# Prefetching the next batch's input on the sync queue and reworking the waits that reach back to the previous trip of the batch loop

A Trainium2 kernel in raw Bass, reviewed for correctness before it was run.

## The reference

~~~python
import numpy as np
import jax
import jax.numpy as jnp
def _softmax(x, axis=-1):
    return jax.nn.softmax(x, axis=axis)
def _gelu(x):
    return jax.nn.gelu(x, approximate=True)
def _silu(x):
    return jax.nn.silu(x)
def _sigmoid(x):
    return jax.nn.sigmoid(x)
def _layernorm(x, axis=-1, eps=1e-05):
    m = jnp.mean(x, axis=axis, keepdims=True)
    v = jnp.var(x, axis=axis, keepdims=True)
    return (x - m) / jnp.sqrt(v + eps)
def _scatter_add(tgt, idx, src, axis=0):
    return tgt.at[idx].add(src)
def _segment_sum(src, seg, n):
    return jax.ops.segment_sum(src, seg, n)
kernel_name = 'mk_prb_d2_jaxref_r8_cc65b2'
def setup_inputs(seed: int=0):
    np.random.seed(seed)
    _w = jnp.asarray
    def _L0_attn_setup():
        import jax, jax.numpy as jnp
        import numpy as np
        NUM_HEADS = 16
        WINDOW = 64
        ROPE_BASE = 10000.0
        def _rotate_half(x):
            h = x.shape[-1] // 2
            return jnp.concatenate([-x[..., h:], x[..., :h]], axis=-1)
        key = jax.random.key(seed)
        ks = jax.random.split(key, 6)
        B, L, D = (2, 256, 128)
        w = 0.02
        return {'x': jax.random.normal(ks[0], (B, L, D), dtype=jnp.float32), 'Wq': jax.random.normal(ks[1], (D, D), dtype=jnp.float32) * w, 'Wk': jax.random.normal(ks[2], (D, D), dtype=jnp.float32) * w, 'Wv': jax.random.normal(ks[3], (D, D), dtype=jnp.float32) * w, 'Wo': jax.random.normal(ks[4], (D, D), dtype=jnp.float32) * w, 'biases': jax.random.normal(ks[5], (NUM_HEADS, WINDOW + 1), dtype=jnp.float32) * w, 'tau': -jnp.ones((NUM_HEADS,), dtype=jnp.float32)}
    _L0_attn_in = _L0_attn_setup()
    def _L0_ffn_setup():
        import jax, jax.numpy as jnp
        import numpy as np
        BLOCK = 16
        _GRID = jnp.array([0.0, 0.5, 1.0, 1.5, 2.0, 3.0, 4.0, 6.0], dtype=jnp.float32)
        _MID = jnp.array([0.25, 0.75, 1.25, 1.75, 2.5, 3.5, 5.0], dtype=jnp.float32)
        def fp4_quant_dequant(x):
            shape = x.shape
            xb = x.reshape(shape[:-1] + (shape[-1] // BLOCK, BLOCK))
            scale = jnp.max(jnp.abs(xb), axis=-1, keepdims=True) / 6.0
            scale = jnp.maximum(scale, jnp.float32(1e-12))
            xn = xb / scale
            idx = jnp.searchsorted(_MID, jnp.abs(xn))
            q = _GRID[idx] * jnp.sign(xn) * scale
            return q.reshape(shape)
        def fp4_linear(x, w):
            xq = fp4_quant_dequant(x)
            wq = fp4_quant_dequant(w)
            return jnp.einsum('bsk,nk->bsn', xq, wq)
        key = jax.random.key(seed)
        k1, k2, k3, k4 = jax.random.split(key, 4)
        H, I = (128, 352)
        x = jax.random.normal(k1, (4, 512, H), dtype=jnp.float32)
        w_gate = jax.random.normal(k2, (I, H), dtype=jnp.float32) * 0.02
        w_up = jax.random.normal(k3, (I, H), dtype=jnp.float32) * 0.02
        w_down = jax.random.normal(k4, (H, I), dtype=jnp.float32) * 0.02
        return {'x': x, 'w_gate': w_gate, 'w_up': w_up, 'w_down': w_down}
    _L0_ffn_in = _L0_ffn_setup()
    def _L1_attn_setup():
        import jax, jax.numpy as jnp
        import numpy as np
        DIM = 128
        HEADS = 16
        HEAD_DIM = DIM // HEADS
        SCALE = float(HEAD_DIM ** (-0.25))
        ROPE_BASE = 10000.0
        def apply_rope(x):
            B, N, H, D = x.shape
            half = D // 2
            inv_freq = 1.0 / ROPE_BASE ** (jnp.arange(half, dtype=jnp.float32) / half)
            freqs = jnp.arange(N, dtype=jnp.float32)[:, None] * inv_freq[None, :]
            cos = jnp.cos(freqs)[None, :, None, :].astype(x.dtype)
            sin = jnp.sin(freqs)[None, :, None, :].astype(x.dtype)
            x1, x2 = (x[..., :half], x[..., half:])
            return jnp.concatenate([x1 * cos - x2 * sin, x1 * sin + x2 * cos], axis=-1)
        key = jax.random.key(seed)
        k1, k2, k3 = jax.random.split(key, 3)
        x = jax.random.normal(k1, (4, 512, DIM), dtype=jnp.float32)
        w_qkv = jax.random.normal(k2, (DIM, 3 * DIM), dtype=jnp.float32) * 0.02
        w_out = jax.random.normal(k3, (DIM, DIM), dtype=jnp.float32) * 0.02
        return {'x': x, 'w_qkv': w_qkv, 'w_out': w_out}
    _L1_attn_in = _L1_attn_setup()
    def _L1_ffn_setup():
        import jax, jax.numpy as jnp
        import numpy as np
        B, S, H, I, E, K = (4, 256, 128, 344, 4, 2)
        key = jax.random.key(seed)
        ks = jax.random.split(key, 8)
        inv_h = 1.0 / np.sqrt(H)
        inv_i = 1.0 / np.sqrt(I)
        return {'x': jax.random.normal(ks[0], (B, S, H), jnp.float32), 'gate_w': jax.random.normal(ks[1], (E, H), jnp.float32) * inv_h, 'eg': jax.random.normal(ks[2], (E, I, H), jnp.float32) * inv_h, 'eu': jax.random.normal(ks[3], (E, I, H), jnp.float32) * inv_h, 'ed': jax.random.normal(ks[4], (E, H, I), jnp.float32) * inv_i, 'sg': jax.random.normal(ks[5], (I, H), jnp.float32) * inv_h, 'su': jax.random.normal(ks[6], (I, H), jnp.float32) * inv_h, 'sd': jax.random.normal(ks[7], (H, I), jnp.float32) * inv_i}
    _L1_ffn_in = _L1_ffn_setup()
    _d = {'L0_attn_x': _L0_attn_in['x'], 'L0_attn_Wq': _L0_attn_in['Wq'], 'L0_attn_Wk': _L0_attn_in['Wk'], 'L0_attn_Wv': _L0_attn_in['Wv'], 'L0_attn_Wo': _L0_attn_in['Wo'], 'L0_attn_biases': _L0_attn_in['biases'], 'L0_attn_tau': _L0_attn_in['tau'], 'L0_ffn_w_gate': _L0_ffn_in['w_gate'], 'L0_ffn_w_up': _L0_ffn_in['w_up'], 'L0_ffn_w_down': _L0_ffn_in['w_down'], 'L1_attn_w_qkv': _L1_attn_in['w_qkv'], 'L1_attn_w_out': _L1_attn_in['w_out'], 'L1_ffn_gate_w': _L1_ffn_in['gate_w'], 'L1_ffn_eg': _L1_ffn_in['eg'], 'L1_ffn_eu': _L1_ffn_in['eu'], 'L1_ffn_ed': _L1_ffn_in['ed'], 'L1_ffn_sg': _L1_ffn_in['sg'], 'L1_ffn_su': _L1_ffn_in['su'], 'L1_ffn_sd': _L1_ffn_in['sd']}
    _x0 = _d['L0_attn_x']
    _d['L0_attn_x'] = jax.random.normal(jax.random.fold_in(jax.random.key(seed), 1), (16, 512, 128), dtype=_x0.dtype)
    del _x0
    return _d
def reference(L0_attn_x, L0_attn_Wq, L0_attn_Wk, L0_attn_Wv, L0_attn_Wo, L0_attn_biases, L0_attn_tau, L0_ffn_w_gate, L0_ffn_w_up, L0_ffn_w_down, L1_attn_w_qkv, L1_attn_w_out, L1_ffn_gate_w, L1_ffn_eg, L1_ffn_eu, L1_ffn_ed, L1_ffn_sg, L1_ffn_su, L1_ffn_sd):
    def _L0_attn_ref(x, Wq, Wk, Wv, Wo, biases, tau):
        import jax, jax.numpy as jnp
        import numpy as np
        NUM_HEADS = 16
        WINDOW = 64
        ROPE_BASE = 10000.0
        def _rotate_half(x):
            h = x.shape[-1] // 2
            return jnp.concatenate([-x[..., h:], x[..., :h]], axis=-1)
        B, L, D = x.shape
        H = NUM_HEADS
        hd = D // H
        scale = hd ** (-0.5)
        def proj(W):
            return (x @ W.T).reshape(B, L, H, hd).transpose(0, 2, 1, 3)
        q, k, v = (proj(Wq), proj(Wk), proj(Wv))
        inv_freq = 1.0 / ROPE_BASE ** (jnp.arange(0, hd, 2, dtype=jnp.float32) / hd)
        t = jnp.arange(L, dtype=jnp.float32)
        freqs = t[:, None] * inv_freq[None, :]
        emb = jnp.concatenate([freqs, freqs], axis=-1)
        cos, sin = (jnp.cos(emb), jnp.sin(emb))
        q = q * cos + _rotate_half(q) * sin
        k = k * cos + _rotate_half(k) * sin
        scores = jnp.einsum('bhld,bhmd->bhlm', q, k) * scale
        idx = jnp.arange(L)
        dist = jnp.abs(idx[:, None] - idx[None, :])
        within = (dist <= WINDOW).astype(scores.dtype)
        gb = biases[:, jnp.minimum(dist, WINDOW)] * within[None]
        scores = scores + gb[None]
        causal = idx[None, :] <= idx[:, None]
        scores = jnp.where(causal[None, None], scores, -jnp.inf)
        probs = jax.nn.softmax(scores, axis=-1)
        row = jnp.arange(1, L + 1, dtype=scores.dtype)
        elastic = jax.nn.relu(probs + tau[None, :, None, None] / row[None, None, :, None])
        out = jnp.einsum('bhlm,bhmd->bhld', elastic, v)
        out = out.transpose(0, 2, 1, 3).reshape(B, L, D)
        return out @ Wo.T
    def _L0_ffn_ref(x, w_gate, w_up, w_down):
        import jax, jax.numpy as jnp
        import numpy as np
        BLOCK = 16
        _GRID = jnp.array([0.0, 0.5, 1.0, 1.5, 2.0, 3.0, 4.0, 6.0], dtype=jnp.float32)
        _MID = jnp.array([0.25, 0.75, 1.25, 1.75, 2.5, 3.5, 5.0], dtype=jnp.float32)
        def fp4_quant_dequant(x):
            shape = x.shape
            xb = x.reshape(shape[:-1] + (shape[-1] // BLOCK, BLOCK))
            scale = jnp.max(jnp.abs(xb), axis=-1, keepdims=True) / 6.0
            scale = jnp.maximum(scale, jnp.float32(1e-12))
            xn = xb / scale
            idx = jnp.searchsorted(_MID, jnp.abs(xn))
            q = _GRID[idx] * jnp.sign(xn) * scale
            return q.reshape(shape)
        def fp4_linear(x, w):
            xq = fp4_quant_dequant(x)
            wq = fp4_quant_dequant(w)
            return jnp.einsum('bsk,nk->bsn', xq, wq)
        gate = fp4_linear(x, w_gate)
        y = fp4_linear(x, w_up)
        h = jax.nn.silu(gate) * y
        return fp4_linear(h, w_down)
    def _L1_attn_ref(x, w_qkv, w_out):
        import jax, jax.numpy as jnp
        import numpy as np
        DIM = 128
        HEADS = 16
        HEAD_DIM = DIM // HEADS
        SCALE = float(HEAD_DIM ** (-0.25))
        ROPE_BASE = 10000.0
        def apply_rope(x):
            B, N, H, D = x.shape
            half = D // 2
            inv_freq = 1.0 / ROPE_BASE ** (jnp.arange(half, dtype=jnp.float32) / half)
            freqs = jnp.arange(N, dtype=jnp.float32)[:, None] * inv_freq[None, :]
            cos = jnp.cos(freqs)[None, :, None, :].astype(x.dtype)
            sin = jnp.sin(freqs)[None, :, None, :].astype(x.dtype)
            x1, x2 = (x[..., :half], x[..., half:])
            return jnp.concatenate([x1 * cos - x2 * sin, x1 * sin + x2 * cos], axis=-1)
        B, N, D = x.shape
        qkv = x @ w_qkv
        q, k, v = jnp.split(qkv, 3, axis=-1)
        q = q.reshape(B, N, HEADS, HEAD_DIM)
        k = k.reshape(B, N, HEADS, HEAD_DIM)
        v = v.reshape(B, N, HEADS, HEAD_DIM)
        q = apply_rope(q)
        k = apply_rope(k)
        q = jax.nn.elu(q * SCALE) + 1.0
        k = jax.nn.elu(k * SCALE) + 1.0
        qT = jnp.moveaxis(q, 1, 0)
        kT = jnp.moveaxis(k, 1, 0)
        vT = jnp.moveaxis(v, 1, 0)
        kv0 = jnp.zeros((B, HEADS, HEAD_DIM, HEAD_DIM), dtype=q.dtype)
        ks0 = jnp.zeros((B, HEADS, HEAD_DIM), dtype=q.dtype)
        def step(carry, qkv_t):
            kv, ks = carry
            qt, kt, vt = qkv_t
            kv = kv + jnp.einsum('bhd,bhm->bhdm', kt, vt)
            ks = ks + kt
            denom = jnp.maximum(jnp.einsum('bhd,bhd->bh', qt, ks), 1e-06)
            out_t = jnp.einsum('bhd,bhdm->bhm', qt, kv) / denom[..., None]
            return ((kv, ks), out_t)
        _, outT = jax.lax.scan(step, (kv0, ks0), (qT, kT, vT))
        out = jnp.moveaxis(outT, 0, 1).reshape(B, N, D)
        return out @ w_out
    def _L1_ffn_ref(x, gate_w, eg, eu, ed, sg, su, sd):
        import jax, jax.numpy as jnp
        import numpy as np
        B, S, H, I, E, K = (4, 256, 128, 344, 4, 2)
        xf = x.reshape(-1, x.shape[-1])
        scores = jax.nn.softmax(xf @ gate_w.T, axis=-1)
        topk_w, topk_idx = jax.lax.top_k(scores, K)
        topk_w = topk_w / (topk_w.sum(axis=-1, keepdims=True) + 1e-20)
        comb = jnp.sum(jax.nn.one_hot(topk_idx, E, dtype=x.dtype) * topk_w[..., None], axis=1)
        g = jax.nn.silu(jnp.einsum('nh,eih->eni', xf, eg))
        u = jnp.einsum('nh,eih->eni', xf, eu)
        y_exp = jnp.einsum('eni,ehi->enh', g * u, ed)
        y = jnp.einsum('enh,ne->nh', y_exp, comb)
        y = y + jax.nn.silu(xf @ sg.T) * (xf @ su.T) @ sd.T
        return y.reshape(x.shape)
    x = L0_attn_x
    xn = _layernorm(x, axis=-1)
    x = x + _L0_attn_ref(xn, L0_attn_Wq, L0_attn_Wk, L0_attn_Wv, L0_attn_Wo, L0_attn_biases, L0_attn_tau) + _L0_ffn_ref(xn, L0_ffn_w_gate, L0_ffn_w_up, L0_ffn_w_down)
    xn = _layernorm(x, axis=-1)
    x = x + _L1_attn_ref(xn, L1_attn_w_qkv, L1_attn_w_out) + _L1_ffn_ref(xn, L1_ffn_gate_w, L1_ffn_eg, L1_ffn_eu, L1_ffn_ed, L1_ffn_sg, L1_ffn_su, L1_ffn_sd)
    return x
_drawn_inputs = setup_inputs
def setup_inputs(seed=0):
    import zlib
    import numpy as np
    out = dict(_drawn_inputs(seed))
    spreads = {'L0_attn_tau': (-1.0, 0.6)}
    factors = {'L0_attn_Wq': 8.0,
     'L0_attn_Wk': 8.0,
     'L0_attn_Wv': 8.0,
     'L0_attn_Wo': 8.0,
     'L0_attn_biases': 8.0,
     'L0_ffn_w_gate': 2.964,
     'L0_ffn_w_up': 2.955,
     'L0_ffn_w_down': 2.865,
     'L1_attn_w_qkv': 8.0,
     'L1_attn_w_out': 8.0}
    for name, (base, spread) in spreads.items():
        noise = np.random.default_rng([zlib.crc32(name.encode()), seed]).standard_normal(out[name].shape)
        drawn = base * np.exp(spread * noise) if base else spread * noise
        out[name] = jnp.asarray(drawn.astype(out[name].dtype))
    for name, factor in factors.items():
        out[name] = (out[name] * factor).astype(out[name].dtype)
    return out
~~~

## The kernel before

This version passed the check below.

Parts that the change does not touch are left out, as marked.

~~~python
from contextlib import ExitStack
import numpy as np
import concourse.bass as bass
from concourse import mybir
from concourse.alu_op_type import AluOpType as ALU
ACT = mybir.ActivationFunctionType
AX_X = mybir.AxisListType.X
F32 = mybir.dt.float32
F16 = mybir.dt.float16
I32 = mybir.dt.int32
P = 128
L = 512
T = L // P
D = 128
H = 16
HD = D // H
R = 32
HG = P // R
G = H // HG
WINDOW = 64
MASKED = -60000.0
SLOT_MAX = 24
COL_ONE = HD
ROW_SUM = HD + 1
I0 = 352
I1 = 344
E = 4
NE = E + 1
CH0 = [(0, 128), (128, 128), (256, I0 - 256)]
CH1 = [(0, 128), (128, 128), (256, I1 - 256)]
FP4 = 16
BX = T * D // FP4
BH = T * I0 // FP4
BW = (6 * D + I0) // FP4
HALF_STEP = 1.5 * 2.0 ** 22
EPS = 1e-5
ELASTIC_MAX = 64.0
SC = float(HD) ** -0.25
NQKV1 = 3 * D + E
class Signal:
    def __init__(self, sem, per):
        self.sem, self.per = sem, per
    def at(self, b, k):
        return b * self.per + k
    def before(self, b):
        return b * self.per
def score_jobs():
    jobs = []
    for w in range(1, T + 1):
        n = T // w
        jobs += [(w, h, n) for h in range(0, HG, n)] if w != 3 else [(w, h, 1) for h in range(HG)]
    return jobs
JOBS_A = score_jobs()
JOBS_B = JOBS_A[::-1]
NJ = len(JOBS_A)
HEAD_AT = {NJ * (r + 1) // HG - 1: r for r in range(HG)}
def build(nc, x, wq, wk, wv, wo, bias_q, bias_k, tau, wg, wu, wd, wqkv1, wout1, eg, eu, ed,
          cos, sin, ident, flip, tri, inv_row, sel, head_mask, prefix, lower, sum_row,
          odd, out):
    NB = x.shape[0]
    OFF = [0, 512, 896, 1152]
    with ExitStack() as ctx:
        def sb(name, shape, dt=F32):
            return ctx.enter_context(nc.sbuf_tensor(name, shape, dt))
        def signal(name, per=1):
            return Signal(ctx.enter_context(nc.semaphore(name)), per)
        identf = sb("identf", [P, P])
        flipf = sb("flipf", [P, P])
        flip16 = sb("flip16", [P, P], F16)
        ident16 = sb("ident16", [P, P], F16)
        cos_t = sb("cos_t", [P, T, HD])
        sin_t = sb("sin_t", [P, T, HD])
        tri_t = sb("tri_t", [P, P])
        ones_t = sb("ones_t", [P, R])
        sel_t = sb("sel_t", [P, HG, P], F16)
        odd_row = sb("odd_row", [P, 1])
        sum_row_t = sb("sum_row_t", [P, 2])
        prefix_t = sb("prefix_t", [P, T, T])
        lower_t = sb("lower_t", [P, E, E])
        head_mask_t = sb("head_mask_t", [P, H, 9])
        bias_qs = sb("bias_qs", [P, H, 256], F16)
        bias_kh = sb("bias_kh", [P, H, 192], F16)
        bias_kl = sb("bias_kl", [P, H, 192], F16)
        tau_t = sb("tau_t", [P, G])
        tau_pos = sb("tau_pos", [P, G])
        cut_row = sb("cut_row", [P, G, L])
        minus_half = sb("minus_half", [P, T])
        eps_t = sb("eps_t", [P, T])
        zeros_t = sb("zeros_t", [P, T, H])
        wqkv0_t = sb("wqkv0_t", [P, 3 * D])
        wo_t = sb("wo_t", [P, D])
        wgq = sb("wgq", [P, 384])
        wuq = sb("wuq", [P, 384])
        wdq = sb("wdq", [P, 3, D])
        wqkv1_t = sb("wqkv1_t", [P, NQKV1])
        wout1_t = sb("wout1_t", [P, D])
        eg_t = sb("eg_t", [P, NE, I1])
        eu_t = sb("eu_t", [P, NE, I1])
        ed_t = sb("ed_t", [P, NE, 3, D])
        x_t = sb("x_t", [P, T, D])
        x1 = sb("x1", [P, T, D])
        y_t = sb("y_t", [P, T, D])
        stats = sb("stats", [P, T, 6])
        moments = sb("moments", [P, T, 2])
        rstd = sb("rstd", [P, T])
        xn = sb("xn", [P, T, D])
        xnT = sb("xnT", [P, L])
        xq = sb("xq", [P, T * D])
        xqT = sb("xqT", [P, L])
        q_step = sb("q_step", [P, BH])
# ... lines 111 to 130 left out
        sel_f = wide[:, 0:HG * P].rearrange("p (r n) -> p r n", r=HG)
        bias_f = wide[:, 512:1024].rearrange("p (a n) -> p a n", a=2)
        inv_row_t = wide[:, 1024:1536]
        lin = wide[:, 0:2048].rearrange("p (a h n) -> p a h n", a=4, h=HG)
        h1 = wide[:, 4096:7168].rearrange("p (a c n) -> p a c n", a=2, c=3)
        elu_m = wide[:, 7168:8192].rearrange("p (t n) -> p t n", t=T)
        elu_e = wide[:, 8192:9216].rearrange("p (t n) -> p t n", t=T)
        cut = sb("cut", [P, 2, L])
        cut_hi = sb("cut_hi", [P, L], F16)
        cut_2 = sb("cut_2", [P, L], F16)
        o_stack = sb("o_stack", [P, G, L])
        o_rcp = sb("o_rcp", [P, T, H])
        o_t = sb("o_t", [P, T, D])
        oT = sb("oT", [P, L])
        qT32 = cut[:, 0, :]
        nd = o_stack
        inter = sb("inter", [P, H, 9])
        total = sb("total", [P, H, 9])
        den = sb("den", [P, 2, H])
        state = sb("state", [P, 2, H, 9])
        state_d = sb("state_d", [P, H, 9])
        gl = sb("gl", [P, T, E])
        gmax = sb("gmax", [P, T])
        gs = sb("gs", [P, 4, T, E])
        gsum = sb("gsum", [P, 2, T])
        gcmp = sb("gcmp", [P, 2, T, E, E])
        comb = sb("comb", [P, T, E])
        silu1 = q_m[:, 0:2 * L].rearrange("p (a n) -> p a n", a=2)
        ps = ctx.enter_context(nc.psum_tensor("ps", [P, 8, 512], F32))
        def bank(k):
            return ps[:, k, :]
        def bank16(k):
            return ps[:, k, :].bitcast(F16)
        s_const = signal("constants_loaded")
        s_biasq = [signal("bias_q_loaded0"), signal("bias_q_loaded1")]
        s_bq_used = signal("bias_scratch_used")
        s_set = signal("setup_dve")
        s_setp = signal("setup_pool")
        s_wq = signal("weights_fp4_vector")
        s_wqp = signal("weights_fp4_pool")
        s_bh = signal("bias_high_ready")
        s_wT = signal("weights_turned")
        s_wTs = signal("weights_stored")
        x_in = signal("x_loaded", 16)
        y_out = signal("y_stored", 16)
        stats_ok = signal("stats_ready", 2 * T)
        mom_ok = signal("moments_ready", 2 * T)
        var_ok = signal("variance_ready", 2)
        rstd_ok = signal("rstd_ready", 2)
        xn_ok = signal("xn_ready", 2 * T)
        amax_ok = signal("amax_ready", 2)
        step_ok = signal("fp4_step_ready", 2)
        rcp_ok = signal("fp4_rcp_ready", 2)
        scaled_ok = signal("fp4_scaled", 2)
        pow_ok = signal("fp4_power_ready", 2)
        magic_ok = signal("fp4_magic_ready", 2)
        add_ok = signal("fp4_added", 2)
        rnd_ok = signal("fp4_rounded", 2)
        fp4_ok = signal("fp4_ready", 2)
        turned_ps = signal("turned_in_psum", 3)
        turned_ok = signal("turned_stored", 3)
        qkv_ps = signal("qkv_in_psum", 2 * T)
        prod_ok = signal("rope_products", 2 * T)
        qk_ok = signal("rope_ready", 2 * T)
        v_ok = signal("v_stored", 2 * T)
        glog_ok = signal("router_logits_stored", T)
        elum_ok = signal("elu_negative_part", T)
        elue_ok = signal("elu_exp", T)
        elu_ok = signal("elu_ready", T)
        hi_ok = signal("stack_high", 4 * T)
        lo_ok = signal("stack_low", 4 * T)
        stack_ps = signal("stack_in_psum", 2 * G)
        stack_ok = signal("stack_stored", 2 * G)
        gu_ps = signal("gate_up_in_psum", T)
        silu_ok = signal("silu_ready", T)
        hid_ok = signal("hidden_ready", T)
        vsum_ps = signal("vsum_in_psum", 2)
        vsum_ok = signal("vsum_stored", 2)
        vrest_ok = signal("vrest_ready", 2)
        vcut_ok = signal("vcut_ready", 2)
        a_ps = signal("scores_a_in_psum", G * NJ)
        max_ok = signal("row_max_ready", G * NJ)
        q2_ps = signal("q_with_max_in_psum", G)
        q2_ok = signal("q_with_max_stored", G)
        b_ps = signal("scores_b_in_psum", G * NJ)
        exp_ok = signal("exp_ready", G * NJ)
        sum_ps = signal("sums_in_psum", G)
        cut_ok = signal("cut_ready", G)
        cuthi_ok = signal("cut_high", G)
        cut2_ok = signal("cut_parts", G)
        rep_ps = signal("cut_rows_in_psum", H)
        el_ok = signal("elastic_ready", H)
        pv_ps = signal("pv_in_psum", G)
# ... lines 224 to 232 left out
        y0_ps = signal("layer0_in_psum", 1)
        x1_ok = signal("x1_ready", 1)
        q32_ps = signal("q_turned_in_psum", 1)
        q32_ok = signal("q_turned_stored", 1)
# ... lines 237 to 245 left out
        st_ok = signal("state_ready", T - 1)
        tot_ok = signal("total_ready", T)
        den_ok = signal("denominator_ready", T)
        dr_ok = signal("denominator_rcp", T)
        o1_ok = signal("o1_ready", T)
        o1_ps = signal("o1_turned_in_psum", 1)
        o1T_ok = signal("o1_turned_stored", 1)
        comb_ok = signal("router_weights_ready", 1)
        r_ok = signal("router_step", 14)
        rexp_ok = signal("router_exp", 1)
        gu1_ps = signal("expert_gate_up_in_psum", NE * 3)
        silu1_ok = signal("expert_silu", NE * 3)
        h1_ok = signal("expert_hidden", NE * 3)
        y1_ps = signal("expert_out_in_psum", NE)
        acc_ok = signal("accumulated", E * T + 1)
        def toeplitz(table, h, n):
            return bass.AP(table.tensor, h * table.shape[1], [[1, P], [1, n]])
        consts = [
            (identf[:, :], ident), (flipf[:, :], flip), (cos_t[:, :, :], cos), (sin_t[:, :, :], sin), (tri_t[:, :], tri),
            (sel_f[:, :, :], sel), (head_mask_t[:, :, :], head_mask), (prefix_t[:, :, :], prefix),
            (lower_t[:, :, :], lower), (sum_row_t[:, :], sum_row), (inv_row_t[:, :], inv_row),
            (tau_t[:, :], tau), (odd_row[:, :], odd),
            (wqkv0_t[:, 0:D], wq), (wqkv0_t[:, D:2 * D], wk), (wqkv0_t[:, 2 * D:], wv), (wo_t[:, :], wo),
            (wqkv1_t[:, :], wqkv1), (wout1_t[:, :], wout1), (eg_t[:, :, :], eg), (eu_t[:, :, :], eu),
        ]
        for c, (r0, n) in enumerate(CH1):
            consts.append((ed_t[0:n, :, c, :], ed[:, r0:r0 + n, :].rearrange("e i d -> i e d")))
        for k, w in enumerate((wg, wu)):
            for c, (r0, n) in enumerate(CH0):
                consts.append((hid[0:n, (3 * k + c) * D:(3 * k + c + 1) * D], w[r0:r0 + n, :]))
        consts.append((hid[:, 6 * D:6 * D + I0], wd))
        N_CONST = 16 * len(consts)
        block = ctx.enter_context(nc.Block())
        @block.sync
        def _(sp):
            for dst, src in consts:
                sp.dma_start(dst, src).then_inc(s_const.sem, 16)
            for h in range(H):
                if h >= 2:
                    sp.wait_ge(s_bq_used.sem, h - 1)
                sp.dma_start(bias_f[:, h % 2, :], toeplitz(bias_q, h, 256)).then_inc(s_biasq[h % 2].sem, 16)
            for h in range(H):
                sp.wait_ge(s_bq_used.sem, H + h - 1)
                sp.dma_start(bias_f[:, h % 2, 0:192], toeplitz(bias_k, h, 192)).then_inc(s_biasq[h % 2].sem, 16)
            with sp.Fori(0, NB) as b:
                sp.wait_ge(x1_ok.sem, x1_ok.before(b))
                sp.dma_start(x_t[:, :, :], x[bass.ds(b, 1)].rearrange("b (t p) d -> p (b t) d", p=P)).then_inc(x_in.sem, 16)
                sp.wait_ge(acc_ok.sem, acc_ok.at(b, E * T + 1))
                sp.dma_start(out[bass.ds(b, 1)].rearrange("b (t p) d -> p (b t) d", p=P), y_t[:, :, :]).then_inc(y_out.sem, 16)
            sp.wait_ge(y_out.sem, 16 * NB)
        def blocks(ap, n):
            return ap.rearrange("p (n k) -> p n k", k=FP4)
        @block.vector
        def _(dve):
            def fp4_steps(src, n, amax_s, step_s, rcp_s):
                dve.tensor_reduce(q_amax[:, 0:n], blocks(src, n), AX_X, ALU.max,
                                  apply_absolute_value=True).then_inc(amax_s[0], 1)
                dve.wait_ge(*amax_s)
                dve.tensor_scalar(q_step[:, 0:n], q_amax[:, 0:n], 1.0 / 6.0, 1e-12, ALU.mult, ALU.max).then_inc(step_s[0], 1)
                dve.wait_ge(*step_s)
                dve.reciprocal(q_rcp[:, 0:n], q_step[:, 0:n]).then_inc(rcp_s[0], 1)
            def fp4_magic(n, scaled_s, pow_s, magic_s):
                dve.wait_ge(*scaled_s)
                m = q_m[:, 0:n * FP4]
                dve.tensor_scalar(m.bitcast(I32), q_a[:, 0:n * FP4].bitcast(I32), 0x7F800000, None,
                                  ALU.bitwise_and).then_inc(pow_s[0], 1)
                dve.wait_ge(*pow_s)
                dve.tensor_scalar(m, m, 1.0, HALF_STEP, ALU.max, ALU.mult).then_inc(magic_s[0], 1)
            for k in (2, 5):
                dve.memset(hid[CH0[2][1]:P, k * D:(k + 1) * D], 0.0)
            dve.memset(ones_t[:, :], 1.0).then_inc(s_set.sem, 1)
            dve.memset(eps_t[:, :], EPS)
            dve.memset(zeros_t[:, :, :], 0.0)
            dve.memset(minus_half[:, :], -0.5).then_inc(s_set.sem, 1)
            dve.wait_ge(s_const.sem, N_CONST)
            dve.tensor_copy(flip16[:, :], flipf[:, :])
            dve.tensor_copy(ident16[:, :], identf[:, :]).then_inc(s_set.sem, 1)
            dve.tensor_copy(sel_t[:, :, :], sel_f[:, :, :]).then_inc(s_set.sem, 1)
            dve.tensor_scalar(tau_pos[:, :], tau_t[:, :], 0.0, None, ALU.is_gt).then_inc(s_set.sem, 1)
            for g in range(G):
                dve.tensor_scalar(cut_row[:, g, :], inv_row_t[:, :], tau_t[:, g:g + 1], -1.0, ALU.mult, ALU.mult).then_inc(s_set.sem, 1)
            dve.wait_ge(s_set.sem, 5 + G)
            for g in range(G):
                dve.tensor_scalar(cut_row[:, g, :], cut_row[:, g, :], ELASTIC_MAX, None, ALU.min).then_inc(s_set.sem, 1)
            dve.wait_ge(s_set.sem, 5 + 2 * G)
            for g in range(G):
                dve.tensor_scalar(cut_row[:, g, :], cut_row[:, g, :], sum_row_t[:, 1:2], sum_row_t[:, 0:1], ALU.mult, ALU.add).then_inc(s_set.sem, 1)
            fp4_steps(hid[:, 0:BW * FP4], BW, (s_wq.sem, 1), (s_wq.sem, 2), (s_wq.sem, 3))
            fp4_magic(BW, (s_wqp.sem, 1), (s_wq.sem, 4), (s_wq.sem, 5))
            n = 0
            for h in range(H):
                dve.wait_ge(s_biasq[h % 2].sem, 16 * (h // 2 + 1))
                dve.tensor_copy(bias_qs[:, h, :], bias_f[:, h % 2, :]).then_inc(s_bq_used.sem, 1)
            for h in range(H):
                dve.wait_ge(s_biasq[h % 2].sem, 16 * (H // 2 + h // 2 + 1))
                dve.tensor_copy(bias_kh[:, h, :], bias_f[:, h % 2, 0:192]).then_inc(s_bh.sem, 1)
                dve.wait_ge(s_bh.sem, h + 1)
                dve.tensor_tensor(bias_kl[:, h, :], bias_f[:, h % 2, 0:192], bias_kh[:, h, :], ALU.subtract).then_inc(s_bq_used.sem, 1)
            def norm(b, layer, src):
                for t in range(T):
                    dve.bn_stats(stats[:, t, :], src[:, t, :]).then_inc(stats_ok.sem, 1)
                for t in range(T):
                    dve.wait_ge(stats_ok.sem, stats_ok.at(b, layer * T + t + 1))
                    dve.nop(nofuse=True)
                    dve.bn_aggr(moments[:, t, :], stats[:, t, :]).then_inc(mom_ok.sem, 1)
                dve.wait_ge(rstd_ok.sem, rstd_ok.at(b, layer + 1))
                for t in range(T):
                    dve.tensor_scalar(xn[:, t, :], src[:, t, :], moments[:, t, 0:1], rstd[:, t:t + 1],
                                      ALU.subtract, ALU.mult).then_inc(xn_ok.sem, 1)
            def rope(b, layer, t):
                k = layer * T + t
                dve.wait_ge(qkv_ps.sem, qkv_ps.at(b, k + 1))
                if t >= 2:
                    dve.wait_ge(qk_ok.sem, qk_ok.at(b, k - 1))
                src = bank(t)[:, 0:2 * D].rearrange("p (h x) -> p h x", x=HD)
                a = prod[:, t % 2, 0, :].rearrange("p (h x) -> p h x", x=HD)
                c = prod[:, t % 2, 1, :].rearrange("p (h x) -> p h x", x=HD)
                half = HD // 2
                dve.tensor_tensor(a, src, cos_t[:, t, :].unsqueeze(1).broadcast_to([P, 2 * H, HD]), ALU.mult)
                dve.tensor_tensor(c[:, :, 0:half], src[:, :, half:HD],
                                  sin_t[:, t, 0:half].unsqueeze(1).broadcast_to([P, 2 * H, half]), ALU.mult)
                dve.tensor_tensor(c[:, :, half:HD], src[:, :, 0:half],
                                  sin_t[:, t, half:HD].unsqueeze(1).broadcast_to([P, 2 * H, half]),
                                  ALU.mult).then_inc(prod_ok.sem, 1)
            def row_max(b, g, k):
                w, h0, n = JOBS_A[k]
                dve.wait_ge(a_ps.sem, a_ps.at(b, g * NJ + k + 1))
                dve.tensor_reduce(qx[:, w - 1, HG * g + h0:HG * g + h0 + n, SLOT_MAX],
                                  bank((g * NJ + k) % 2)[:, 0:n * w * P].rearrange("p (h n) -> p h n", h=n),
                                  AX_X, ALU.max, negate=True).then_inc(max_ok.sem, 1)
            def cut_rows(b, g):
                dve.wait_ge(sum_ps.sem, sum_ps.at(b, g + 1))
                dve.tensor_tensor(cut[:, g % 2, :], bank(6), cut_row[:, g, :], ALU.mult).then_inc(cut_ok.sem, 1)
                dve.wait_ge(cut_ok.sem, cut_ok.at(b, g + 1))
                if g == 0:
                    dve.wait_ge(rep_ps.sem, rep_ps.before(b))
                else:
                    dve.wait_ge(rep_ps.sem, rep_ps.at(b, HG * g))
                dve.tensor_scalar(cut_hi[:, :], cut[:, g % 2, :], 0.0, odd_row[:, 0:1], ALU.max, ALU.mult).then_inc(cuthi_ok.sem, 1)
                dve.wait_ge(cuthi_ok.sem, cuthi_ok.at(b, g + 1))
                dve.scalar_tensor_tensor(out=cut_2[:, :], in0=cut[:, g % 2, :], scalar=0.0, in1=cut_hi[:, :],
                                         op0=ALU.max, op1=ALU.subtract).then_inc(cut2_ok.sem, 1)
            def elastic(b, g, r):
                dve.wait_ge(rep_ps.sem, rep_ps.at(b, HG * g + r + 1))
                for j in range(T):
                    e = probs[:, g % 2, r, OFF[j]:OFF[j] + (T - j) * P]
                    last = dve.tensor_tensor(e, e, bank(4 + r % 2)[:, j * P:L], ALU.max)
                last.then_inc(el_ok.sem, 1)
            def uncut(b, g):
                dve.wait_ge(pv_ps.sem, pv_ps.at(b, g + 1))
                for t in range(T):
                    s = slice(t * P, (t + 1) * P)
                    dve.scalar_tensor_tensor(out=o_stack[:, g, s], in0=cut[:, g % 2, s], scalar=vcut[:, g, t:t + 1],
                                             in1=bank(7)[:, s], op0=ALU.mult, op1=ALU.add).then_inc(os_ok.sem, 1)
            def body(b):
                dve.wait_ge(x_in.sem, x_in.at(b, 16))
                dve.wait_ge(y_out.sem, y_out.before(b))
                norm(b, 0, x_t)
                dve.wait_ge(xn_ok.sem, xn_ok.at(b, T))
                fp4_steps(xn[:, :, :].rearrange("p t d -> p (t d)"), BX, (amax_ok.sem, amax_ok.at(b, 1)),
                          (step_ok.sem, step_ok.at(b, 1)), (rcp_ok.sem, rcp_ok.at(b, 1)))
                fp4_magic(BX, (scaled_ok.sem, scaled_ok.at(b, 1)), (pow_ok.sem, pow_ok.at(b, 1)),
                          (magic_ok.sem, magic_ok.at(b, 1)))
                for t in range(T):
                    rope(b, 0, t)
                for t in range(T):
                    dve.wait_ge(silu_ok.sem, silu_ok.at(b, t + 1))
                    dve.tensor_tensor(hid[:, t * I0:(t + 1) * I0], gate_s[:, t % 2, :],
                                      bank(2 * (t % 2) + 1)[:, 0:I0], ALU.mult).then_inc(hid_ok.sem, 1)
                dve.wait_ge(hid_ok.sem, hid_ok.at(b, T))
                dve.wait_ge(fp4_ok.sem, fp4_ok.at(b, 1))
                fp4_steps(hid[:, :], BH, (amax_ok.sem, amax_ok.at(b, 2)),
                          (step_ok.sem, step_ok.at(b, 2)), (rcp_ok.sem, rcp_ok.at(b, 2)))
                dve.wait_ge(vsum_ok.sem, vsum_ok.at(b, 2))
                dve.tensor_tensor(vrest[:, :, :], vcut[:, :, T - 1:T].broadcast_to([P, G, T]), vcut[:, :, :],
                                  ALU.subtract).then_inc(vrest_ok.sem, 1)
                dve.wait_ge(vrest_ok.sem, vrest_ok.at(b, 1))
                dve.tensor_tensor(vrest[:, :, :], vrest[:, :, :], tau_pos[:, :].unsqueeze(2).broadcast_to([P, G, T]),
                                  ALU.mult).then_inc(vrest_ok.sem, 1)
                dve.wait_ge(vrest_ok.sem, vrest_ok.at(b, 2))
                dve.tensor_tensor(vrest[:, :, :], vrest[:, :, :], vcut[:, :, :], ALU.add).then_inc(vcut_ok.sem, 1)
# ... lines 427 to 451 left out
                dve.tensor_tensor(x1[:, :, :], x_t[:, :, :], bank(7).rearrange("p (t d) -> p t d", t=T),
                                  ALU.add).then_inc(x1_ok.sem, 1)
                dve.wait_ge(x1_ok.sem, x1_ok.at(b, 1))
                norm(b, 1, x1)
                for t in range(T):
# ... lines 457 to 472 left out
                for t in range(T):
                    if t < T - 1:
                        dve.wait_ge(kv_ps.sem, kv_ps.at(b, t + 1))
                        kv = bank(7)[:, 0:9 * H].rearrange("p (h c) -> p h c", c=9)
                        dve.tensor_tensor(state_d[:, :, :] if t else state[:, 0], kv, head_mask_t[:, :, :],
                                          ALU.mult).then_inc((kvd_ok if t else st_ok).sem, 1)
                        if t:
                            dve.wait_ge(kvd_ok.sem, kvd_ok.at(b, t))
# ... lines 481 to 534 left out
            def finish_token(b, t):
# ... lines 536 to 539 left out
                if t == 0:
                    dve.tensor_copy(total[:, :, :], fin).then_inc(tot_ok.sem, 1)
                else:
                    dve.wait_ge(int_ok.sem, int_ok.at(b, t))
                    dve.tensor_tensor(total[:, :, :], fin, inter[:, :, :], ALU.add).then_inc(tot_ok.sem, 1)
# ... lines 545 to 551 left out
            def accumulate(b, e):
                dve.wait_ge(y1_ps.sem, y1_ps.at(b, e + 1))
                y = bank(4 + e % 2).rearrange("p (t d) -> p t d", t=T)
                if e < E:
                    if e == 0:
                        dve.wait_ge(comb_ok.sem, comb_ok.at(b, 1))
                    for t in range(T):
                        if e:
                            dve.wait_ge(acc_ok.sem, acc_ok.at(b, (e - 1) * T + t + 1))
                        dve.scalar_tensor_tensor(out=x1[:, t, :], in0=y[:, t, :], scalar=comb[:, t, e:e + 1],
                                                 in1=x1[:, t, :], op0=ALU.mult, op1=ALU.add).then_inc(acc_ok.sem, 1)
                else:
                    dve.wait_ge(acc_ok.sem, acc_ok.at(b, E * T))
                    dve.tensor_tensor(y_t[:, :, :], x1[:, :, :], y, ALU.add).then_inc(acc_ok.sem, 1)
            with dve.Fori(0, NB) as b:
                body(b)
        @block.gpsimd
        def _(pool):
# ... lines 570 to 577 left out
            def by_block(v, n):
                return v[:, 0:n].unsqueeze(2).broadcast_to([P, n, FP4])
            def fp4_scaled(src, n, wait, done):
                pool.wait_ge(*wait)
# ... lines 582 to 590 left out
            W = hid[:, 0:BW * FP4]
            fp4_scaled(W, BW, (s_wq.sem, 3), s_wqp.sem)
            fp4_round(W, BW, (s_wq.sem, 5), (s_wqp.sem, 2), (s_wqp.sem, 3), s_wqp.sem)
            def rstd_of(b, layer):
                pool.wait_ge(mom_ok.sem, mom_ok.at(b, (layer + 1) * T))
                pool.tensor_tensor(rstd[:, :], moments[:, :, 1], eps_t[:, :], ALU.add).then_inc(var_ok.sem, 1)
                pool.wait_ge(var_ok.sem, var_ok.at(b, layer + 1))
                pool.tensor_tensor(rstd[:, :], rstd[:, :], minus_half[:, :], ALU.pow).then_inc(rstd_ok.sem, 1)
# ... lines 599 to 602 left out
            def stack_low(b, layer, t):
# ... lines 604 to 608 left out
                pool.tensor_tensor(kx[:, t, :, 8:16], kk, kx[:, t, :, 0:8], ALU.subtract).then_inc(lo_ok.sem, 1)
            with pool.Fori(0, NB) as b:
                rstd_of(b, 0)
                xs = xn[:, :, :].rearrange("p t d -> p (t d)")
# ... lines 613 to 631 left out
        def _(act):
# ... lines 633 to 635 left out
            def store_v(b, layer, t):
                k = layer * T + t
                if layer == 0:
                    act.wait_ge(prod_ok.sem, prod_ok.at(b, k + 1))
                else:
                    act.wait_ge(glog_ok.sem, glog_ok.at(b, t + 1))
                act.copy(vx[:, t, :, 0:HD], bank(t)[:, 2 * D:3 * D].rearrange("p (h x) -> p h x", x=HD)).then_inc(v_ok.sem, 1)
            def stack_high(b, layer, t):
                k = layer * T + t
                if layer:
                    act.wait_ge(elu_ok.sem, elu_ok.at(b, t + 1))
                else:
                    act.wait_ge(qk_ok.sem, qk_ok.at(b, k + 1))
                q = qk[:, t, 0:D].rearrange("p (h x) -> p h x", x=HD).unsqueeze(2).broadcast_to([P, H, 2, HD])
# ... lines 650 to 661 left out
            for k in range(3):
                act.wait_ge(s_wT.sem, k + 1)
                if k < 2:
                    act.copy((wgq, wuq)[k][:, :], bank(k)[:, 0:384]).then_inc(s_wTs.sem, 1)
                else:
                    act.copy(wdq[:, 0:2, :], bank(2)[:, 0:2 * D].rearrange("p (c d) -> p c d", c=2)).then_inc(s_wTs.sem, 1)
                    act.copy(wdq[0:CH0[2][1], 2, :], bank(2)[0:CH0[2][1], 2 * D:3 * D]).then_inc(s_wTs.sem, 1)
            act.wait_ge(s_setp.sem, 7)
            with act.Fori(0, NB) as b:
                turned(b, 0, 6, xnT[:, :])
                for t in range(T):
# ... lines 673 to 736 left out
        def _(pe):
# ... lines 738 to 755 left out
            def qkv(b, layer, t):
                w = wqkv1_t if layer else wqkv0_t
                pe.matmul(bank(t)[:, 0:w.shape[1]], xnT[:, t * P:(t + 1) * P], w[:, :], start=True, stop=True).then_inc(qkv_ps.sem, 1)
            def stack(b, layer, g, dst_bank):
# ... lines 760 to 767 left out
            def scores_a(b, g, k):
# ... lines 769 to 773 left out
                for m in range(n):
                    r = h0 + m
                    o = bank(u % 2)[:, m * w * P:(m + 1) * w * P]
                    pe.matmul(o, qT[:, g % 2, i * P:(i + 1) * P], kZ[:, g % 2, r, 0:w * P], start=True, stop=False)
                    lo = WINDOW if i else P
                    last = pe.matmul(o[:, (i - 1) * P + lo:(i + 1) * P], flip16[:, :], bias_qs[:, HG * g + r, lo:256],
                                     start=False, stop=True)
                last.then_inc(a_ps.sem, 1)
            def scores_b(b, g, k):
                w, h0, n = JOBS_B[k]
                j = T - w
                if k >= 2:
                    pe.wait_ge(exp_ok.sem, exp_ok.at(b, g * NJ + k - 1))
                for m in range(n):
                    r = h0 + m
                    o = bank(2 + k % 2)[:, m * w * P:(m + 1) * w * P]
                    pe.matmul(o, kZ[:, g % 2, r, j * P:(j + 1) * P], q2T[:, g % 2, j * P:L], start=True, stop=False)
                    nb = 192 if w > 1 else P
                    pe.matmul(o[:, 0:nb], flip16[:, :], bias_kh[:, HG * g + r, 0:nb], start=False, stop=False)
                    last = pe.matmul(o[:, 0:nb], flip16[:, :], bias_kl[:, HG * g + r, 0:nb], start=False, stop=True)
                last.then_inc(b_ps.sem, 1)
            def over_keys(g, weights, out_bank):
                for j in range(T):
                    for r in range(HG):
                        last = pe.matmul(out_bank[R * r:R * (r + 1), j * P:L], weights(j, r),
                                         probs[:, g % 2, r, OFF[j]:OFF[j] + (T - j) * P],
                                         start=(j == 0), stop=(j == T - 1))
                return last
            def sums(b, g):
                pe.wait_ge(exp_ok.sem, exp_ok.at(b, (g + 1) * NJ))
                if g:
                    pe.wait_ge(cut_ok.sem, cut_ok.at(b, g))
                over_keys(g, lambda j, r: ones_t[:, :], bank(6)).then_inc(sum_ps.sem, 1)
            def cut_to_rows(b, g, r):
                if r == 0:
                    pe.wait_ge(cut2_ok.sem, cut2_ok.at(b, g + 1))
                if g or r >= 2:
                    pe.wait_ge(el_ok.sem, el_ok.at(b, HG * g + r - 1))
                pe.matmul(bank(4 + r % 2), sel_t[:, r, :], cut_2[:, :], start=True, stop=True).then_inc(rep_ps.sem, 1)
            def pv(b, g):
                pe.wait_ge(el_ok.sem, el_ok.at(b, HG * (g + 1)))
                if g:
                    pe.wait_ge(os_ok.sem, os_ok.at(b, T * g))
                over_keys(g, lambda j, r: vx[:, j, HG * g + r, :], bank(7)).then_inc(pv_ps.sem, 1)
            def body(b):
                pe.wait_ge(xn_ok.sem, xn_ok.at(b, T))
                turn(lambda t: xn[:, t, :], 6, turned_ps)
                pe.wait_ge(turned_ok.sem, turned_ok.at(b, 1))
                pe.wait_ge(acc_ok.sem, acc_ok.before(b))
                for t in range(T):
                    qkv(b, 0, t)
                pe.wait_ge(fp4_ok.sem, fp4_ok.at(b, 1))
                turn(lambda t: xq[:, t * D:(t + 1) * D], 7, turned_ps)
                stack(b, 0, 0, 4)
                pe.wait_ge(v_ok.sem, v_ok.at(b, T))
                for j in range(T):
                    last = pe.matmul(bank(6)[0:T, 0:D], prefix_t[:, j, :], vx[:, j, :, 0:HD], start=(j == 0), stop=(j == T - 1))
                last.then_inc(vsum_ps.sem, 1)
                pe.wait_ge(turned_ok.sem, turned_ok.at(b, 2))
                for t in range(T):
                    if t >= 2:
                        pe.wait_ge(hid_ok.sem, hid_ok.at(b, t - 1))
                    pe.matmul(bank(2 * (t % 2))[:, 0:I0], xqT[:, t * P:(t + 1) * P], wgq[:, 0:I0], start=True, stop=True)
                    pe.matmul(bank(2 * (t % 2) + 1)[:, 0:I0], xqT[:, t * P:(t + 1) * P], wuq[:, 0:I0],
                              start=True, stop=True).then_inc(gu_ps.sem, 1)
                pe.wait_ge(vsum_ok.sem, vsum_ok.at(b, 1))
                pe.nop(nofuse=True)
                for g in range(G):
                    last = pe.transpose(bank(7)[:, g * T:(g + 1) * T], vsum[0:T, HG * g:HG * (g + 1), :].rearrange("p h r -> p (h r)"),
                                        identf[0:T, 0:T])
                last.then_inc(vsum_ps.sem, 1)
                pe.wait_ge(stack_ok.sem, stack_ok.at(b, 1))
                pe.wait_ge(hid_ok.sem, hid_ok.at(b, T))
                for k in range(NJ):
                    scores_a(b, 0, k)
                for g in range(G + 1):
                    if g < G:
                        pe.wait_ge(max_ok.sem, max_ok.at(b, (g + 1) * NJ))
                        if g:
                            pe.wait_ge(exp_ok.sem, exp_ok.at(b, g * NJ))
                        for t in range(T):
                            last = pe.transpose(bank16(2)[:, t * P:(t + 1) * P],
                                                qx[:, t, HG * g:HG * (g + 1), :].rearrange("p h r -> p (h r)"), id16)
                        last.then_inc(q2_ps.sem, 1)
                        if g + 1 < G:
                            stack(b, 0, g + 1, 3)
                    if g >= 1:
                        sums(b, g - 1)
                    if g >= 2:
                        pv(b, g - 2)
                    if g + 1 < G:
                        pe.wait_ge(stack_ok.sem, stack_ok.at(b, g + 2))
                    if g < G:
# ... lines 867 to 960 left out
            def down(b, e):
                pe.wait_ge(h1_ok.sem, h1_ok.at(b, 3 * e + 3))
                if e >= 2:
                    pe.wait_ge(acc_ok.sem, acc_ok.at(b, (e - 1) * T))
                if e == E:
                    pe.wait_ge(o1T_ok.sem, o1T_ok.at(b, 1))
# ... lines 967 to 973 left out
                last.then_inc(y1_ps.sem, 1)
            with pe.Fori(0, NB) as b:
                body(b)
def shape_constants():
# ... lines 978 to 996 left out
    odd = (p % R % 2 == 1).astype(f)
    return {
        "cos": cos, "sin": sin, "ident": np.eye(P, dtype=f), "flip": np.eye(P, dtype=f)[::-1],
        "tri": (p[:, None] <= p[None, :]).astype(f),
# ... lines 1001 to 1003 left out
def kernel(**inputs):
# ... lines 1005 to 1026 left out
    for name, v in data.items():
        v = np.ascontiguousarray(v)
        arrays[name] = v
        args[name] = nc.dram_tensor(name, v.shape, mybir.dt.from_np(v.dtype), kind="ExternalInput").ap()
    out = nc.dram_tensor("out", a["L0_attn_x"].shape, F32, kind="ExternalOutput").ap()
    build(nc, out=out, **args)
    r = run_bass_kernel_spmd(nc, [arrays], core_ids=[0])
    return r.results[0]["out"]
~~~

## The change

The input load for batch b + 1 is issued as soon as batch b has formed `x1`, so the transfer runs underneath layer 1 instead of after the store. The sync engine therefore loads batch 0 ahead of its loop, makes NB - 1 trips of load-next and store-current, and stores the last batch after the loop. Waits that reach back one trip are removed where another chain already gives the order. The one that remains, on `y_out`, starts from a base count of one, given by a setup memset, so no trip waits for zero.

~~~diff
--- before.py
+++ after.py
@@ -37,14 +37,15 @@
 ELASTIC_MAX = 64.0
 SC = float(HD) ** -0.25
 NQKV1 = 3 * D + E
 class Signal:
-    def __init__(self, sem, per):
-        self.sem, self.per = sem, per
+    def __init__(self, sem, per, first):
+        self.sem, self.per, self.first = sem, per, first
     def at(self, b, k):
-        return b * self.per + k
+        return b * self.per + self.first + k
     def before(self, b):
-        return b * self.per
+        assert self.first
+        return b * self.per + self.first
 def score_jobs():
     jobs = []
     for w in range(1, T + 1):
         n = T // w
@@ -61,10 +62,10 @@
     OFF = [0, 512, 896, 1152]
     with ExitStack() as ctx:
         def sb(name, shape, dt=F32):
             return ctx.enter_context(nc.sbuf_tensor(name, shape, dt))
-        def signal(name, per=1):
-            return Signal(ctx.enter_context(nc.semaphore(name)), per)
+        def signal(name, per=1, first=0):
+            return Signal(ctx.enter_context(nc.semaphore(name)), per, first)
         identf = sb("identf", [P, P])
         flipf = sb("flipf", [P, P])
         flip16 = sb("flip16", [P, P], F16)
         ident16 = sb("ident16", [P, P], F16)
@@ -171,9 +172,9 @@
         s_bh = signal("bias_high_ready")
         s_wT = signal("weights_turned")
         s_wTs = signal("weights_stored")
         x_in = signal("x_loaded", 16)
-        y_out = signal("y_stored", 16)
+        y_out = signal("y_stored", 16, first=1)
         stats_ok = signal("stats_ready", 2 * T)
         mom_ok = signal("moments_ready", 2 * T)
         var_ok = signal("variance_ready", 2)
         rstd_ok = signal("rstd_ready", 2)
@@ -286,14 +287,20 @@
                 sp.dma_start(bias_f[:, h % 2, :], toeplitz(bias_q, h, 256)).then_inc(s_biasq[h % 2].sem, 16)
             for h in range(H):
                 sp.wait_ge(s_bq_used.sem, H + h - 1)
                 sp.dma_start(bias_f[:, h % 2, 0:192], toeplitz(bias_k, h, 192)).then_inc(s_biasq[h % 2].sem, 16)
-            with sp.Fori(0, NB) as b:
-                sp.wait_ge(x1_ok.sem, x1_ok.before(b))
+            def load(b):
                 sp.dma_start(x_t[:, :, :], x[bass.ds(b, 1)].rearrange("b (t p) d -> p (b t) d", p=P)).then_inc(x_in.sem, 16)
+            def store(b):
                 sp.wait_ge(acc_ok.sem, acc_ok.at(b, E * T + 1))
                 sp.dma_start(out[bass.ds(b, 1)].rearrange("b (t p) d -> p (b t) d", p=P), y_t[:, :, :]).then_inc(y_out.sem, 16)
-            sp.wait_ge(y_out.sem, 16 * NB)
+            load(0)
+            with sp.Fori(0, NB - 1) as b:
+                sp.wait_ge(x1_ok.sem, x1_ok.at(b, 1))
+                load(b + 1)
+                store(b)
+            store(NB - 1)
+            sp.wait_ge(y_out.sem, y_out.before(NB))
         def blocks(ap, n):
             return ap.rearrange("p (n k) -> p n k", k=FP4)
         @block.vector
         def _(dve):
@@ -313,9 +320,9 @@
                 dve.tensor_scalar(m, m, 1.0, HALF_STEP, ALU.max, ALU.mult).then_inc(magic_s[0], 1)
             for k in (2, 5):
                 dve.memset(hid[CH0[2][1]:P, k * D:(k + 1) * D], 0.0)
             dve.memset(ones_t[:, :], 1.0).then_inc(s_set.sem, 1)
-            dve.memset(eps_t[:, :], EPS)
+            dve.memset(eps_t[:, :], EPS).then_inc(y_out.sem, 1)
             dve.memset(zeros_t[:, :, :], 0.0)
             dve.memset(minus_half[:, :], -0.5).then_inc(s_set.sem, 1)
             dve.wait_ge(s_const.sem, N_CONST)
             dve.tensor_copy(flip16[:, :], flipf[:, :])
@@ -376,11 +383,9 @@
             def cut_rows(b, g):
                 dve.wait_ge(sum_ps.sem, sum_ps.at(b, g + 1))
                 dve.tensor_tensor(cut[:, g % 2, :], bank(6), cut_row[:, g, :], ALU.mult).then_inc(cut_ok.sem, 1)
                 dve.wait_ge(cut_ok.sem, cut_ok.at(b, g + 1))
-                if g == 0:
-                    dve.wait_ge(rep_ps.sem, rep_ps.before(b))
-                else:
+                if g:
                     dve.wait_ge(rep_ps.sem, rep_ps.at(b, HG * g))
                 dve.tensor_scalar(cut_hi[:, :], cut[:, g % 2, :], 0.0, odd_row[:, 0:1], ALU.max, ALU.mult).then_inc(cuthi_ok.sem, 1)
                 dve.wait_ge(cuthi_ok.sem, cuthi_ok.at(b, g + 1))
                 dve.scalar_tensor_tensor(out=cut_2[:, :], in0=cut[:, g % 2, :], scalar=0.0, in1=cut_hi[:, :],
@@ -818,9 +823,8 @@
             def body(b):
                 pe.wait_ge(xn_ok.sem, xn_ok.at(b, T))
                 turn(lambda t: xn[:, t, :], 6, turned_ps)
                 pe.wait_ge(turned_ok.sem, turned_ok.at(b, 1))
-                pe.wait_ge(acc_ok.sem, acc_ok.before(b))
                 for t in range(T):
                     qkv(b, 0, t)
                 pe.wait_ge(fp4_ok.sem, fp4_ok.at(b, 1))
                 turn(lambda t: xq[:, t * D:(t + 1) * D], 7, turned_ps)
~~~

## The check

The check is the build for the chip, then a run in the instruction-level simulator with its race detector on. The run must end, and the outputs must be finite and agree with the reference within bounds. The ways it can end:

A. it passes
B. a data race: two accesses to the same memory (SBUF, PSUM or DRAM) that nothing orders, a PSUM bank conflict among them
C. a semaphore race: a wait that different increments can meet, or an increment or clear that is not ordered with a wait and can change what the wait sees
D. deadlock or hang: instructions wait on each other for ever, whether the build finds the cycle, the simulator stops, or the run times out
E. NaN or inf turns up in an output or on the way
F. wrong values: finite, but they differ from the reference by more than the check allows
G. a read of memory that was never written or still holds another tile's data, or an access out of bounds
H. the build refuses the kernel: no space, an operand or instruction that the hardware rules do not allow, or a check of the builder such as low-precision accumulation
I. the chip stops the program with an error

## The review, before the run

**`x_t`, the buffer now refilled early.** It is written by `load` and read by DVE in `norm(b, 0, x_t)` and in the add that increments `x1_ok`.
- `sp.wait_ge(x1_ok.sem, x1_ok.at(b, 1))` waits for b + 1, and the increment sits on the last visible reader. Earlier DVE reads precede it, with `stats_ok` and `xn_ok` waited on between.
- Layer 1 reads `x1`, a separate tensor, and `y_t` is separate too. The old order delayed this load until after `acc_ok` of the batch, so a layer-1 use of `x_t` would now race. None is visible.

**`x_in`.** `load(b + 1)` follows `x1_ok(b)`, which follows DVE's wait for 16b + 16. Two loads never share the semaphore in flight.

**`x1_ok` and `acc_ok` on SP.** DVE can increment `x1_ok` again only after `x_in` of the next batch, which SP issues after its wait. It can increment `acc_ok` again only after `y_out` shows the store that followed SP's wait.

**Trip counts.** With NB = 16, SP loads 0, then 1 to 15 in the loop. It stores 0 to 14 in the loop and 15 after it. The largest index in `ds(b + 1, 1)` is 15. Other engines still make 16 trips. Each SP wait needs only loads and stores issued earlier, so there is no cycle.

**`y_out`.** This is the place that deserves the least trust, because a compute engine and a DMA now increment one semaphore.
- The memset of `eps_t` gives 1, and each store gives 16. DVE waits 16b + 1: 1, 17, ..., 241. SP's last wait is `y_out.before(NB)` = 257 = 1 + 256.
- For b = 0 only the memset can satisfy the wait, since `store(0)` needs `acc_ok` at 21, which DVE reaches after that wait.
- For b = 1, 17 needs the memset and all 16 parts of `store(0)`. `store(1)` cannot help for the same reason. No partial completion of a later store can fill a count.
- The Trainium skill's page "DMA: Bandwidth & Descriptors" advises a dedicated semaphore that is 0 at first DMA use, with waits at multiples of 16. This code departs from that, but the exact counting above remains sound. A builder or detector rule against mixing is the residual risk.

**Removed `acc_ok.before(b)` on PE.** It protected PSUM banks before `qkv(b, 0, t)`.
- PE still waits on `xn_ok.at(b, T)`. DVE produces that after `dve.wait_ge(y_out.sem, y_out.before(b))`, which implies the previous store and hence all 21 `acc_ok` increments.
- More directly, DVE's `accumulate(b-1, E)` waited on `y1_ps`, and PE's `down` had waited on `h1_ok`. The readers of the expert banks were therefore finished.

**Removed `rep_ps.before(b)` on DVE.** It protected `cut_2` from being overwritten under the previous batch's selector matmuls. `elastic(b-1, G-1, HG-1)` waits for `rep_ps.at(b-1, 16)` on the same engine, so the order is already there. The waits for `g` above 0 stay.

**`assert self.first`.** The three other visible `before` calls, on `x1_ok`, `rep_ps` and `acc_ok`, are gone. A remaining call in an omitted part would stop the build.

**Other signals.** `first=0` leaves every `at` value unchanged. `s_set` counts are untouched, because the memset that gained an increment had none before.

**Shapes, layout and numerics.** The DMA patterns are the same as before. `load(0)` and `store(NB - 1)` use constant starts. No arithmetic changes, and no new uninitialised read appears. `y_t` is rewritten only after DVE has waited for the previous store.

Chances: A 87%, B 3%, C 4%, D 1%, E 0.5%, F 0.5%, G 0.5%, H 3%, I 0.5%.

Forecast: A.

## The result

The version passed the check.

## Which parts matter

Each of these was run through the same check:

- the change without its part at lines 290 to 295 (from `with sp.Fori(0, NB) as b:`) of the kernel before: was refused by the build ("AssertionError:  /   line 1030, in kernel: build(nc, out=out, **args) /   line 280, in build: @block.sync")
- the change without its part at lines 317 to 317 (from `dve.memset(eps_t[:, :], EPS)`) of the kernel before: deadlocked ("DeadlockException: Deadlock detected! / simulate(): machine quiescent with 19 timeline(s) still parked — deadlock: /   core 0 I-1172: parked on SemWait { wait: SyncWait { sync_type: semaphore, id: 114, ant_name: Some("moments_ready"), wait_mode: sem_ge_reg, wait_value: None, wait_reg: Some("Pool_tmp_1169") }, receive_overhead_ns: 35 }")

## Why

The change moves one load earlier, removes two waits, and gives `y_out` a base of one. It holds because the order that each of the two removed waits gave is still given by another chain, layer 1 does not use the `x_t` that is now loaded early, and the new base is matched by a real increment.

**The early load.** `load(b + 1)` stands after `sp.wait_ge(x1_ok.sem, x1_ok.at(b, 1))`, a wait for b + 1. The increment sits on the DVE add that reads `x_t` into `x1`. Layer 1 then works from `x1`, as in `norm(b, 1, x1)`. A layer-1 read of `x_t` would have raced with the load (not run). `x1_ok` cannot run ahead of SP, because the next add needs `x_in`, which SP feeds only after its own wait.

**Trips.** With NB = 16, batch 0 is loaded before the loop, batches 1 to 15 in it. Stores 0 to 14 are in the loop and 15 after it. Keeping NB trips would make `load(b + 1)` reach index 16 (not run).

**The count on `y_out`.** The `eps_t` memset gives 1 and each store 16. DVE waits 16b + 1, so 1 at b = 0 and 17 at b = 1. `store(b)` needs `acc_ok` at 17b + 17 (`E * T + 1` is 17), which DVE reaches only after its wait at the head of the same body. A later store therefore cannot fill in for an earlier one. The last wait, `y_out.before(NB)`, is 257, exactly 1 + 256. The old `16 * NB` would be 256, one short, so it could be met with one part of the last store still outstanding (not run).

**The base increment decides.** Without it the run deadlocked. In code order DVE stands at `dve.wait_ge(y_out.sem, y_out.before(b))`, wanting 1. The only other source is `store(0)`. SP must first pass waits on `x1_ok` and `acc_ok`, both raised by DVE later in that body. Pool is parked on `moments_ready`, which DVE's `norm` raises after the blocked wait. The printed text shows only the Pool waiter; the DVE and SP places are read from the code.

**The assert decides too.** With the old SP loop kept, the build refused it with an AssertionError inside `@block.sync`. That fits `x1_ok.before(b)` meeting `assert self.first` with `first` at 0.

**The removed waits.**
- `acc_ok.before(b)` on PE is covered by `pe.wait_ge(xn_ok.sem, xn_ok.at(b, T))`. DVE raises `xn_ok` for trip b after its `y_out` wait, which needs the previous store, which needs all 17 `acc_ok` increments of the previous batch.
- `rep_ps.before(b)` is 16b. `elastic` for the last group and row of the previous batch waits for `HG * g + r + 1` = 16 of that batch, the same number, on the same engine.

Neither removal was run alone. The pass with the race detector on agrees with these chains. The evidence does not settle whether the prefetch saves time, since no timing is shown.

## On a chip

The skill page "DMA: Bandwidth & Descriptors" says to dedicate a semaphore to DMA, that it must be 0 at its first DMA use, and to wait for multiples of 16. Here `y_out` already holds 1 before the first store and is waited on at 16b + 1, so the simulator pass leaves open whether a chip run accepts that mix; nothing shown tests it.

## The review in hindsight

The forecast was right. The deciding step was the count on `y_out`: "For b = 0 only the memset can satisfy the wait, since `store(0)` needs `acc_ok` at 21, which DVE reaches after that wait." The run without the memset's increment deadlocked, as that sentence implies. The number in it is wrong: with E = 4 and T = 4, `acc_ok` counts `E * T + 1` = 17 per batch, so `store(0)` waits for 17, and the review's "all 21 `acc_ok` increments" has the same slip. The order does not depend on the number.

The remark that a remaining `before` call "would stop the build" was also borne out by the run with the old SP loop. Both removed waits were closed with a named chain instead of being taken as redundant.

One sentence is loose: "Each SP wait needs only loads and stores issued earlier, so there is no cycle." It leaves out the setup increment, on which the absence of a cycle also depends. The `y_out` paragraph supplies it, so the conclusion stands.

## What to carry to other kernels

The rule quoted under On a chip speaks against a nonzero base on a semaphore that DMAs increment, and a simulator pass does not lift it. When a semaphore is given a nonzero base, find the increment that supplies the base and check that it does not lie behind the first wait; here the run without it deadlocked on the first batch. Every wait on that semaphore must then carry the base, the final one after the loop included. An assert in the helper that computes wait values turns a forgotten call of that helper into a refusal by the build; it does not see a wait written as a literal, such as the old `16 * NB`. When a wait on an earlier trip is removed, name the chain that still gives the same count.
